# A change to a kernel

A Trainium2 kernel in Tile for eight cores. Each change is traced through the code before it is run; then its result is given, and at the end why.

## The inputs

From the reference program:

~~~python
kernel_name = 'mk_seq_preln_d1_jaxref_r8_a2981b'
_drawn_inputs = setup_float32
def setup_float32(seed: int=0):
    np.random.seed(seed)
    _w = jnp.asarray
    def _L0_attn_setup():
        import jax, jax.numpy as jnp
        import numpy as np
        D_K, D_MODEL, NUM_HEADS = (64, 128, 16)
        def _xavier(key, shape):
            fan_in, fan_out = (shape[-2], shape[-1])
            limit = float(np.sqrt(6.0 / (fan_in + fan_out)))
            return jax.random.uniform(key, shape, jnp.float32, -limit, limit)
        key = jax.random.key(0)
        kx, kq, kk, kv, ko = jax.random.split(key, 5)
        x = jax.random.normal(kx, (2, 256, D_MODEL), dtype=jnp.float32)
        w_q = _xavier(kq, (NUM_HEADS, D_MODEL, D_K))
        w_k = _xavier(kk, (NUM_HEADS, D_MODEL, D_K))
        w_v = _xavier(kv, (NUM_HEADS, D_MODEL, D_K))
        w_o = _xavier(ko, (NUM_HEADS * D_K, D_MODEL))
        return {'x': x, 'w_q': w_q, 'w_k': w_k, 'w_v': w_v, 'w_o': w_o}
    _L0_attn_in = _L0_attn_setup()
    def _L0_ffn_setup():
        import math
        import jax, jax.numpy as jnp
        import numpy as np
        B, S, D, F, E = (8, 256, 128, 512, 8)
        CAPACITY_FACTOR = 1.0
        key = jax.random.key(0)
        k1, k2, k3, k4 = jax.random.split(key, 4)
        x = jax.random.normal(k1, (B, S, D), dtype=jnp.float32)
        Wr = jax.random.normal(k2, (D, E), dtype=jnp.float32) * (1.0 / math.sqrt(D))
        W1 = jax.random.normal(k3, (E, D, F), dtype=jnp.float32) * (1.0 / math.sqrt(D))
        W2 = jax.random.normal(k4, (E, F, D), dtype=jnp.float32) * (1.0 / math.sqrt(F))
        return {'x': x, 'Wr': Wr, 'W1': W1, 'W2': W2}
    _L0_ffn_in = _L0_ffn_setup()
    _d = {'L0_attn_x': _L0_attn_in['x'], 'L0_attn_w_q': _L0_attn_in['w_q'], 'L0_attn_w_k': _L0_attn_in['w_k'], 'L0_attn_w_v': _L0_attn_in['w_v'], 'L0_attn_w_o': _L0_attn_in['w_o'], 'L0_ffn_Wr': _L0_ffn_in['Wr'], 'L0_ffn_W1': _L0_ffn_in['W1'], 'L0_ffn_W2': _L0_ffn_in['W2']}
    _x0 = _d['L0_attn_x']
    _d['L0_attn_x'] = jax.random.normal(jax.random.fold_in(jax.random.key(0), 1), (4, 1024, 128), dtype=_x0.dtype)
    del _x0
    return _d
def setup_float32(seed=0):
    import zlib
    import numpy as np
    out = dict(_drawn_inputs(seed))
    spreads = {}
    factors = {}
    for name, (base, spread) in spreads.items():
        noise = np.random.default_rng([zlib.crc32(name.encode()), seed]).standard_normal(out[name].shape)
        drawn = base * np.exp(spread * noise) if base else spread * noise
        out[name] = jnp.asarray(drawn.astype(out[name].dtype))
    for name, factor in factors.items():
        out[name] = (out[name] * factor).astype(out[name].dtype)
    return out
def setup_inputs():
    return {k: jnp.asarray(v).astype(jnp.bfloat16) for k, v in setup_float32(0).items()}
~~~

## The kernel

This version passes the check below.

~~~python
import numpy as np
import concourse.bass as bass
import concourse.tile as tile
from concourse import mybir
from concourse.libnrt import (
    PhysicalAddress,
    get_dma_mask_from_physical,
    logical_to_physical_core_id,
)
F32 = mybir.dt.float32
BF16 = mybir.dt.bfloat16
U32 = mybir.dt.uint32
ACTF = mybir.ActivationFunctionType
ALU = mybir.AluOpType
AX = mybir.AxisListType
POOL = mybir.EngineType.Pool
CHIP = [list(range(8))]
E_N = 8
CAP = 512.0
EPS = 1e-5
def input_shard_spec():
    return {"L0_attn_x": (("core_a", "core_b"), None, None)}
def route(arm, target_rank):
    rank = arm.logical % 8
    lg = arm.logical - rank + target_rank
    pd = logical_to_physical_core_id(lg, arm.node_id_4, trn_type="TRN2")
    pa = PhysicalAddress.from_phys(pd)
    mask = get_dma_mask_from_physical(arm.pa.phys, pd)
    return pa, mask
def popcount(x):
    return bin(x).count("1")
def kernel(tc, ins, outs):
    nc = tc.nc
    x_in = ins["L0_attn_x"]
    wq_in, wk_in, wv_in = ins["L0_attn_w_q"], ins["L0_attn_w_k"], ins["L0_attn_w_v"]
    wo_in = ins["L0_attn_w_o"]
    wr_in, w1_in, w2_in = ins["L0_ffn_Wr"], ins["L0_ffn_W1"], ins["L0_ffn_W2"]
    out = outs[0]
    with (
        tc.sbuf_pool(name="const", bufs=1) as cp,
        tc.sbuf_pool(name="work", bufs=2) as wp,
        tc.psum_pool(name="psS", bufs=3) as psS,
        tc.psum_pool(name="psM", bufs=1) as psM,
    ):
        xt = cp.tile([128, 8, 128], BF16, name="xt")
        for hf, eng in ((0, nc.sync), (1, nc.scalar)):
            eng.dma_start(
                out=xt[:, 4 * hf:4 * hf + 4, :],
                in_=x_in[0, 512 * hf:512 * hf + 512, :].rearrange("(p j) d -> p j d", j=4),
            )
        nc.scalar.preload_act_table_set("natural_log_exp_and_others")
        spid = nc.sync.partition_id()
        spar = spid % 2
        wk = cp.tile([128, 8, 64], BF16, name="wk")
        wq = cp.tile([128, 8, 64], BF16, name="wq")
        wv = cp.tile([128, 8, 64], BF16, name="wv")
        for t, src in ((wk, wk_in), (wq, wq_in), (wv, wv_in)):
            nc.sync.dma_start(out=t[:], in_=src[bass.ds(spar * 8, 8), :, :].rearrange("h d k -> d h k"))
        wo = cp.tile([128, 4, 128], BF16, name="wo")
        nc.sync.dma_start(out=wo[:], in_=wo_in[bass.ds(spar * 512, 512), :].rearrange("(g p) d -> p g d", p=128))
        tri = nc.inline_tensor(np.tril(np.ones((8, 8), np.float32), -1).copy(), name="tri8")
        prevm = cp.tile([1, 8], F32, name="prevm")
        nc.sync.dma_start(out=prevm[:], in_=tri[bass.ds(spid, 1), :])
        wr = cp.tile([128, 8], BF16, name="wr")
        nc.sync.dma_start(out=wr[:], in_=wr_in[:, :])
        w1 = cp.tile([128, E_N, 512], BF16, name="w1")
        w2 = cp.tile([128, E_N, 4, 128], BF16, name="w2")
        for g in range(2):
            es = slice(4 * g, 4 * g + 4)
            nc.sync.dma_start(out=w1[:, es], in_=w1_in[es, :, :].rearrange("e d f -> d e f"))
            nc.sync.dma_start(out=w2[:, es], in_=w2_in[es, :, :].rearrange("e (p t) d -> p e t d", t=4))
        w1v = w1[:].rearrange("d e (p t) -> d e t p", t=4)
        ppar = nc.gpsimd.partition_id() % 2
        ident = cp.tile([128, 128], BF16, name="ident")
        nc.gpsimd.memset(ident[:], 1.0)
        nc.gpsimd.affine_select(
            out=ident[:], in_=ident[:], compare_op=ALU.is_equal, fill=0.0, base=0,
            pattern=[[-1, 128]], channel_multiplier=1,
        )
        vaug = [cp.tile([128, 8, 2, 65], BF16, name=f"vaug{i}") for i in range(4)]
        for v in vaug:
            nc.gpsimd.memset(v[:, :, :, 64:65], 1.0)
        lst = cp.tile([128, 128], BF16, name="lst")
        nc.gpsimd.memset(lst[:], 1.0)
        nc.gpsimd.affine_select(
            out=lst[:], in_=lst[:], compare_op=ALU.is_gt, fill=0.0, base=0,
            pattern=[[1, 128]], channel_multiplier=-1,
        )
        iota8 = cp.tile([128, 8], F32, name="iota8")
        nc.gpsimd.iota(iota8[:], pattern=[[1, 8]], base=0, channel_multiplier=0, allow_small_or_imprecise_dtypes=True)
        epst = cp.tile([128, 1], F32, name="epst")
        nc.vector.memset(epst[:], EPS)
        ones_row = cp.tile([1, 128], F32, name="ones_row")
        nc.vector.memset(ones_row[:], 1.0)
        ones_col = cp.tile([128, 1], BF16, name="ones_col")
        nc.vector.memset(ones_col[:], 1.0)
        psend = cp.tile([128, 4, 128], BF16, name="psend")
        precv = cp.tile([128, 4, 128], BF16, name="precv")
        cnt_send = cp.tile([1, 8], F32, name="cnt_send")
        cnt_recv = cp.tile([1, 8, 8], F32, name="cnt_recv")
        osend = cp.tile([128, 4, 128], BF16, name="osend")
        orecv = cp.tile([128, 8, 4, 128], BF16, name="orecv")
        nc.gpsimd.memset(orecv[:], 0.0)
        mbank = psM.tile([128, 4, 256], F32, name="mbank")
        mctr = [0]
        def mslot(shape, dt, name):
            k = mctr[0] % 4
            mctr[0] += 1
            ap = mbank[:, k, :]
            if dt == BF16:
                ap = ap.bitcast(BF16)
            n = int(np.prod(shape[1:]))
            ap = ap[:shape[0], :n]
            if len(shape) == 3:
                ap = ap.rearrange("p (a b) -> p a b", a=shape[1])
            return ap
        xn = cp.tile([128, 8, 128], BF16, name="xn")
        xnT = [cp.tile([128, 512], BF16, name=f"xnT{i}") for i in range(2)]
        base = [cp.tile([128, 2, 128], F32, name=f"base{j}") for j in range(4)]
        for hf in range(2):
            st = wp.tile([128, 4, 6], F32, name="st")
            mv = wp.tile([128, 4, 2], F32, name="mv")
            for j in range(4):
                nc.vector.bn_stats(st[:, j, :], xt[:, 4 * hf + j, :])
            for j in range(4):
                nc.vector.bn_aggr(mv[:, j, :], st[:, j, :])
            lnv = wp.tile([128, 4], F32, name="lnv")
            rstd = wp.tile([128, 4], F32, name="rstd")
            nb = wp.tile([128, 4], F32, name="nb")
            nc.scalar.activation(lnv[:], mv[:, :, 1], ACTF.Ln, bias=epst[:])
            nc.scalar.activation(rstd[:], lnv[:], ACTF.Exp, scale=-0.5)
            nc.vector.scalar_tensor_tensor(nb[:], mv[:, :, 0], -1.0, rstd[:], op0=ALU.mult, op1=ALU.mult)
            for j in range(4):
                b = 4 * hf + j
                if j < 2:
                    nc.vector.tensor_scalar(
                        xn[:, b, :], xt[:, b, :], mv[:, j, 0:1], rstd[:, j:j + 1],
                        op0=ALU.subtract, op1=ALU.mult,
                    )
                else:
                    nc.scalar.activation(
                        xn[:, b, :], xt[:, b, :], ACTF.Identity, bias=nb[:, j:j + 1], scale=rstd[:, j:j + 1]
                    )
            tp = mslot([128, 4, 128], BF16, "tp")
            for j in range(4):
                nc.tensor.transpose(tp[:, j, :], xn[:, 4 * hf + j, :], ident[:])
            nc.vector.tensor_copy(xnT[hf][:].rearrange("d (j p) -> d j p", j=4), tp)
        for j in range(4):
            for hf in range(2):
                nc.gpsimd.tensor_tensor(base[j][:, hf], xt[:, 4 * hf + j], xn[:, 4 * hf + j], op=ALU.add)
        KT = [[cp.tile([128, 512], BF16, name=f"KT{i}_{c}") for c in range(2)] for i in range(4)]
        QT = [cp.tile([128, 2, 512], BF16, name=f"QT{i}") for i in range(4)]
        QL = [cp.tile([128, 2, 128], BF16, name=f"QL{i}") for i in range(4)]
        def hpw(w, hp):
            return w[:, 2 * hp:2 * hp + 2, :].rearrange("d h k -> d (h k)")
        def evac(eng, dst, src):
            if eng == "act":
                nc.scalar.copy(dst, src)
            else:
                nc.vector.tensor_copy(dst, src)
        def proj_kq(w, hp, dst, hf, q, eng="dve"):
            ps = mslot([128, 256], F32, "pj")
            nc.tensor.matmul(ps, lhsT=hpw(w, hp), rhs=xnT[hf][:, 256 * q:256 * q + 256], start=True, stop=True)
            evac(eng, dst[:, 256 * q:256 * q + 256], ps)
        def proj_v(hp, b, eng="dve"):
            ps = mslot([128, 2, 128], F32, "pv")
            for j in range(2):
                bb = b + j
                nc.tensor.matmul(
                    ps[:, j, :], lhsT=xnT[bb // 4][:, 128 * (bb % 4):128 * (bb % 4) + 128], rhs=hpw(wv, hp),
                    start=True, stop=True,
                )
            evac(eng, vaug[hp][:, b:b + 2, :, 0:64], ps.rearrange("p j (h k) -> p j h k", h=2))
        def last_q(hp):
            nc.gpsimd.tensor_copy(QL[hp][:, 0, :], QT[hp][:, bass.ds(ppar, 1), 384:512].rearrange("p o c -> p (o c)"))
            nc.gpsimd.tensor_copy(QL[hp][:, 1, :], QT[hp][:, bass.ds(1 - ppar, 1), 384:512].rearrange("p o c -> p (o c)"))
        def proj(hp):
            for hf in range(2):
                for q in range(2):
                    proj_kq(wk, hp, KT[hp][hf], hf, q)
                    yield 132
                for q in range(2):
                    proj_kq(wq, hp, QT[hp][:, hf], hf, q)
                    yield 132
            last_q(hp)
            for b in range(0, 8, 2):
                proj_v(hp, b)
                yield 132
        zb = [cp.tile([128, 512], BF16, name=f"zb{i}") for i in range(8)]
        rcs = cp.tile([128, 8, 8], F32, name="rcs")
        def qcols(hp, qb):
            if qb % 4 == 3:
                return QL[hp][:, qb // 4, :]
            return QT[hp][:, qb // 4, 128 * (qb % 4):128 * (qb % 4) + 128]
        def qk(hp, qb, kh):
            s = psS.tile([128, 2, 4, 128], F32, name="S", tag="S")
            q = qcols(hp, qb)
            for k in range(4):
                for i in range(2):
                    nc.tensor.matmul(
                        s[:, i, k, :], lhsT=KT[hp][kh][64 * i:64 * i + 64, 128 * k:128 * k + 128],
                        rhs=q[64 * i:64 * i + 64, :], start=True, stop=True,
                    )
            p = wp.tile([128, 2, 4, 128], BF16, name="P", tag="P", bufs=8)
            nc.scalar.activation(p[:], s[:], ACTF.Exp, scale=0.125)
            return p
        def pv(hp, qb, ps):
            o = mslot([128, 2, 65], F32, "O")
            for i in range(2):
                for kt in range(8):
                    nc.tensor.matmul(
                        o[:, i, :], lhsT=ps[kt // 4][:, i, kt % 4, :], rhs=vaug[hp][:, kt, i, :],
                        start=(kt == 0), stop=(kt == 7),
                    )
            rc = rcs[:, qb, 2 * hp:2 * hp + 2]
            nc.vector.reciprocal(rc, o[:, :, 64])
            nc.vector.tensor_tensor(
                zb[qb][:, 128 * hp:128 * hp + 128].rearrange("p (i k) -> p i k", i=2),
                o[:, :, 0:64], rc[:, :, None].to_broadcast([128, 2, 64]), op=ALU.mult,
            )
        part = [cp.tile([128, 2, 128], F32, name=f"part{j}") for j in range(3)]
        OH = cp.tile([128, 4, 8], BF16, name="OH")
        prob = cp.tile([128, 4], F32, name="prob")
        hres = cp.tile([128, 4, 128], F32, name="hres")
        hpre = cp.tile([128, 4, 128], F32, name="hpre")
        ysb = cp.tile([128, 4, 128], F32, name="ysb")
        def z_attn(qb, then=None):
            tp = mslot([128, 4, 128], BF16, "ztp")
            for g in range(4):
                nc.tensor.transpose(tp[:, g, :], zb[qb][:, 128 * g:128 * g + 128], ident[:])
            zT = wp.tile([128, 4, 128], BF16, name="zT")
            nc.vector.tensor_copy(zT[:], tp)
            yield 264
            yield None
            a = mslot([128, 128], F32, "attn")
            for g in range(4):
                nc.tensor.matmul(a, lhsT=zT[:, g, :], rhs=wo[:, g, :], start=(g == 0), stop=(g == 3))
            j, hf = qb % 4, qb // 4
            if j < 3:
                nc.vector.tensor_copy(part[j][:, hf, :], a)
            elif hf == 1:
                nc.vector.tensor_copy(psend[:, 3, :], a)
            else:
                nc.vector.tensor_tensor(hres[:, 3, :], a, hpre[:, 3, :], op=ALU.add)
            yield 264
            if then is not None:
                then()
        def moe(j, tail=False):
            if j < 3:
                nc.vector.tensor_tensor(hres[:, j, :], hpre[:, j, :], precv[:, j, :], op=ALU.add)
            h = hres[:, j, :]
            st = wp.tile([128, 6], F32, name="st2")
            mv = wp.tile([128, 2], F32, name="mv2")
            nc.vector.bn_stats(st[:], h)
            nc.vector.bn_aggr(mv[:], st[:])
            lnv = wp.tile([128, 1], F32, name="lnv2")
            rstd = wp.tile([128, 1], F32, name="rstd2")
            nc.scalar.activation(lnv[:], mv[:, 1:2], ACTF.Ln, bias=epst[:])
            nc.scalar.activation(rstd[:], lnv[:], ACTF.Exp, scale=-0.5)
            h2 = wp.tile([128, 128], BF16, name="h2")
            nc.vector.tensor_scalar(h2[:], h, mv[:, 0:1], rstd[:], op0=ALU.subtract, op1=ALU.mult)
            yield None
            yield None
            yield None
            tp = mslot([128, 128], BF16, "h2tp")
            nc.tensor.transpose(tp, h2[:], ident[:])
            h2T = wp.tile([128, 128], BF16, name="h2T")
            nc.vector.tensor_copy(h2T[:], tp)
            yield 66
            yield None
            lg = mslot([128, 8], F32, "lg")
            nc.tensor.matmul(lg, lhsT=h2T[:], rhs=wr[:], start=True, stop=True)
            lgs = wp.tile([128, 8], F32, name="lgs")
            nc.vector.tensor_copy(lgs[:], lg)
            mx = wp.tile([128, 8], F32, name="mx")
            nc.vector.max(mx[:], lgs[:])
            mi = wp.tile([128, 8], U32, name="mi")
            nc.vector.max_index(mi[:], mx[:], lgs[:])
            mif = wp.tile([128, 1], F32, name="mif")
            nc.vector.tensor_copy(mif[:], mi[:, 0:1])
            ohf = wp.tile([128, 8], F32, name="ohf")
            nc.vector.tensor_scalar(ohf[:], iota8[:], mif[:], None, op0=ALU.is_equal)
            nc.vector.tensor_copy(OH[:, j, :], ohf[:])
            nmx = wp.tile([128, 1], F32, name="nmx")
            nc.vector.tensor_scalar(nmx[:], mx[:, 0:1], -1.0, None, op0=ALU.mult)
            ex = wp.tile([128, 8], F32, name="ex")
            se = wp.tile([128, 1], F32, name="se")
            nc.scalar.activation(ex[:], lgs[:], ACTF.Exp, bias=nmx[:], accum_out=se[:])
            nc.vector.reciprocal(prob[:, j:j + 1], se[:])
            yield 30
            hs = {}
            def up(e):
                hs[e] = wp.tile([128, 4, 128], BF16, name="hs", tag="hs", bufs=5)
                for q in range(2):
                    ps = mslot([128, 2, 128], F32, "hT")
                    for t in range(2):
                        nc.tensor.matmul(ps[:, t, :], lhsT=w1v[:, e, 2 * q + t, :], rhs=h2T[:], start=True, stop=True)
                    dst = hs[e][:, 2 * q:2 * q + 2, :]
                    if tail and q == 1:
                        nc.scalar.activation(dst, ps, ACTF.Relu)
                    else:
                        nc.vector.tensor_scalar(dst, ps, 0.0, None, op0=ALU.max)
                    yield 132
            def down(e):
                y = mslot([128, 2, 128], F32, "y")
                for i in range(2):
                    for t in range(4):
                        nc.tensor.matmul(
                            y[:, i, :], lhsT=hs[e + i][:, t, :], rhs=w2[:, e + i, t, :],
                            start=(t == 0), stop=(t == 3),
                        )
                acc = ysb[:, j, :]
                for i in range(2):
                    if e + i == 0:
                        nc.vector.tensor_scalar(acc, y[:, 0, :], ohf[:, 0:1], None, op0=ALU.mult)
                    else:
                        nc.vector.scalar_tensor_tensor(
                            acc, y[:, i, :], ohf[:, e + i:e + i + 1], acc, op0=ALU.mult, op1=ALU.add
                        )
            for e in range(E_N):
                yield from up(e)
                if e % 2 == 0 and e >= 2:
                    down(e - 2)
                    yield 528
            down(6)
            yield 528
        bg = []
        def pump(budget):
            for it in bg:
                it[1] = False
            while budget > 0:
                live = [it for it in bg if not it[1]]
                if not live:
                    return
                for it in live:
                    if budget <= 0:
                        break
                    try:
                        c = next(it[0])
                        if c is None:
                            it[1] = True
                        else:
                            budget -= c
                    except StopIteration:
                        bg.remove(it)
        def drain(gen):
            for it in list(bg):
                if it[0] is gen:
                    for _ in gen:
                        pass
                    bg.remove(it)
        def add(gen):
            bg.append([gen, False])
            return gen
        PA = 4
        with tc.collective(
            replica_groups=CHIP,
            shared_outs=[precv[:], cnt_recv[:], orecv[:]],
            sems=PA + 2,
        ) as cc:
            s_cnt, s_out = cc.sems[PA], cc.sems[PA + 1]
            def send_pair(j):
                n = None
                for arm in tc.SwitchCoreId([POOL], n=256):
                    rank = arm.logical % 8
                    pa, mask = route(arm, rank ^ 1)
                    n = popcount(mask) if n is None else n
                    assert n == popcount(mask)
                    cc.remote_dma(
                        precv[:, j, :], psend[:, j, :], remote_sem=cc.sems[j],
                        pid=pa.pnc, routing_id=pa.rid, dma_engine_mask=mask,
                    )
                cc.wait_inc(cc.sems[j], n, acquire=[precv[:]])
            def pair_done(j):
                o = lambda t, r: t[:, bass.ds(r, 1), :].rearrange("p o d -> p (o d)")
                nc.gpsimd.tensor_copy(psend[:, j, :], o(part[j], 1 - ppar))
                nc.gpsimd.tensor_tensor(hpre[:, j, :], o(part[j], ppar), o(base[j], ppar), op=ALU.add)
                send_pair(j)
                add(moe(j))
            def last_pre():
                send_pair(3)
                nc.gpsimd.tensor_tensor(
                    hpre[:, 3, :], base[3][:, bass.ds(ppar, 1), :].rearrange("p o d -> p (o d)"), precv[:, 3, :],
                    op=ALU.add,
                )
            groups = []
            for hp in range(4):
                groups.append([(hp, 0, 0), (hp, 1, 0)])
                groups.append([(hp, 0, 1), (hp, 1, 1)])
                groups.append([(hp, 4, 0), (hp, 4, 1)])
            for qb in (5, 2, 6, 7, 3):
                for hp in range(4):
                    groups.append([(hp, qb, 0), (hp, qb, 1)])
            for q in range(2):
                proj_kq(wk, 0, KT[0][0], 0, q, "dve" if q == 0 else "act")
                proj_kq(wq, 0, QT[0][:, 0], 0, q, "dve" if q == 0 else "act")
            with tc.manual_schedule(engines={mybir.EngineType.PE}):
                P = {}
                pend = []
                gens = {}
                finished = {}
                def run_pv():
                    while pend:
                        hp, qb = pend.pop(0)
                        pv(hp, qb, (P.pop((hp, qb, 0)), P.pop((hp, qb, 1))))
                        finished[qb] = finished.get(qb, 0) + 1
                        if finished[qb] == 4:
                            then = None
                            if qb in (4, 5, 6):
                                then = (lambda j: (lambda: pair_done(j)))(qb - 4)
                            elif qb == 7:
                                then = last_pre
                            if qb != 3:
                                add(z_attn(qb, then))
                for gi, grp in enumerate(groups):
                    hp0 = grp[0][0]
                    if hp0 in gens:
                        drain(gens.pop(hp0))
                    if gi == 2:
                        pass
                    for u in grp:
                        P[u] = qk(*u)
                    if gi == 0:
                        for q in range(2):
                            proj_kq(wk, 0, KT[0][1], 1, q, "dve")
                        for b in range(0, 4, 2):
                            proj_v(0, b)
                    elif gi == 1:
                        for q in range(2):
                            proj_kq(wq, 0, QT[0][:, 1], 1, q, "dve")
                        last_q(0)
                        for b in range(4, 8, 2):
                            proj_v(0, b)
                    if gi % 3 == 1 and gi < 9:
                        hp = gi // 3 + 1
                        gens[hp] = add(proj(hp))
                    pump(200)
                    run_pv()
                    pump(500)
                    for u in grp:
                        if u[2] == 1:
                            pend.append((u[0], u[1]))
                run_pv()
            for _ in z_attn(3):
                pass
            add(moe(3, True))
            while bg:
                pump(10000)
            s4 = cp.tile([128, 8], BF16, name="s4")
            pj = cp.tile([128, 4, 8], BF16, name="pjx")
            sb = cp.tile([128, 4, 8], BF16, name="sbx")
            nc.vector.memset(pj[:, 0, :], 0.0)
            nc.vector.tensor_copy(pj[:, 1, :], OH[:, 0, :])
            nc.vector.tensor_tensor(pj[:, 2, :], pj[:, 1, :], OH[:, 1, :], op=ALU.add)
            nc.vector.tensor_tensor(pj[:, 3, :], pj[:, 2, :], OH[:, 2, :], op=ALU.add)
            nc.vector.tensor_tensor(s4[:], pj[:, 3, :], OH[:, 3, :], op=ALU.add)
            nc.vector.tensor_copy(sb[:], s4[:, None, :].to_broadcast([128, 4, 8]))
            cps = mslot([1, 8], F32, "cps")
            nc.tensor.matmul(cps, lhsT=ones_col[:], rhs=s4[:], start=True, stop=True)
            nc.vector.tensor_copy(cnt_send[:], cps)
            inc = cc.remote_dma_broadcast_einops(
                cnt_recv[:], cnt_send[:], remote_sem=s_cnt, repeat="R p f -> S p R f"
            )
            cc.wait_inc(s_cnt, inc, acquire=[cnt_recv[:]])
            off = cp.tile([1, 8], F32, name="off")
            cm = cp.tile([1, 8, 8], F32, name="cm")
            nc.vector.tensor_tensor(cm[:], cnt_recv[:], prevm[:, :, None].to_broadcast([1, 8, 8]), op=ALU.mult)
            nc.vector.tensor_reduce(off[:], cm[:].rearrange("o r e -> o e r"), axis=AX.X, op=ALU.add)
            off4 = cp.tile([1, 4, 8], F32, name="off4")
            nc.vector.tensor_copy(off4[:], off[:, None, :].to_broadcast([1, 4, 8]))
            rk = mslot([128, 4, 8], F32, "rk")
            rkf = rk.rearrange("p j e -> p (j e)")
            nc.tensor.matmul(rkf, lhsT=lst[:], rhs=sb[:].rearrange("p j e -> p (j e)"), start=True, stop=False)
            nc.tensor.matmul(rkf, lhsT=ident[:], rhs=pj[:].rearrange("p j e -> p (j e)"), start=False, stop=False)
            nc.tensor.matmul(rkf, lhsT=ones_row[:], rhs=off4[:].rearrange("p j e -> p (j e)"), start=False, stop=True)
            kp = cp.tile([128, 4, 8], F32, name="kp")
            nc.vector.scalar_tensor_tensor(kp[:], rk, CAP, OH[:], op0=ALU.is_lt, op1=ALU.mult)
            keep = cp.tile([128, 4], F32, name="keep")
            nc.vector.tensor_reduce(keep[:], kp[:], axis=AX.X, op=ALU.add)
            cf = cp.tile([128, 4], F32, name="cf")
            nc.vector.tensor_tensor(cf[:], keep[:], prob[:], op=ALU.mult)
            for j in range(4):
                nc.vector.scalar_tensor_tensor(
                    osend[:, j, :], ysb[:, j, :], cf[:, j:j + 1], hres[:, j, :], op0=ALU.mult, op1=ALU.add
                )
            for arm in tc.SwitchCoreId([POOL], n=256):
                rank = arm.logical % 8
                if rank == 0:
                    cnt = 0
                    for r in range(1, 8):
                        lg = arm.logical + r
                        ps_ = logical_to_physical_core_id(lg, arm.node_id_4, trn_type="TRN2")
                        cnt += popcount(get_dma_mask_from_physical(ps_, arm.pa.phys))
                    cc.wait_inc(s_out, cnt, acquire=[orecv[:]])
                else:
                    pa, mask = route(arm, 0)
                    cc.remote_dma(
                        orecv[:, rank], osend[:], remote_sem=s_out,
                        pid=pa.pnc, routing_id=pa.rid, dma_engine_mask=mask,
                    )
            ov = out[:, :, :].rearrange("b s d -> (b s) d").rearrange("(r p j) d -> p r j d", r=8, j=4)
            nc.sync.dma_start(out=ov[:, 0], in_=osend[:])
            nc.sync.dma_start(out=ov[:, 1:8], in_=orecv[:, 1:8])
~~~

## The check

Each version is built for the chip and then run in the instruction-level simulator with its race detector on. The run must end, and the outputs must be finite and agree with the reference within bounds. A version can fail by a data race, a semaphore race, a deadlock, NaN or inf, wrong values, a read of memory that it has not written, or a refusal by the build. The simulator fills memory that was never written with NaN and refuses most reads of bytes that still belong to an earlier tile. Tile gives a tile its slot at its first write; tiles of one tag take their slots in the order in which the code first writes them, while other ready work may be reordered; a deadlock over slots is found when the kernel is built. The race detector takes semaphore waits and drains, with what follows from them, as order. Queue order serves between TensorE's matmuls and transposes, except in the row-tile case below; on another engine it does not order a compute instruction's write after an earlier compute instruction's read, whatever the distance. It also counts as data races, when nothing orders them, two engines on one PSUM bank and 32-partition quadrant, reads included; two matmuls from different row tiles of one tiling mode into one bank and quadrant; and two Pool instructions in which different Q7 cores both read or both write the same 16 partitions, the cores being counted from each operand's start partition. A wait on an engine's compute instruction covers its earlier compute instructions. Most reads of SBUF or PSUM bytes last written under another tensor's name are refused, padding included.

## Change 1, to the kernel above

~~~diff
--- before.py
+++ after.py
@@ -16,6 +16,8 @@
 POOL = mybir.EngineType.Pool
 CHIP = [list(range(8))]
 E_N = 8
+S_BUFS, S_SPLIT, M_BUFS, GROUP = 5, True, 3, 2
+BUDGET = (200, 600)
 CAP = 512.0
 EPS = 1e-5
 def input_shard_spec():
@@ -39,8 +41,8 @@
     with (
         tc.sbuf_pool(name="const", bufs=1) as cp,
         tc.sbuf_pool(name="work", bufs=2) as wp,
-        tc.psum_pool(name="psS", bufs=3) as psS,
-        tc.psum_pool(name="psM", bufs=1) as psM,
+        tc.psum_pool(name="psS", bufs=S_BUFS) as psS,
+        tc.psum_pool(name="psM", bufs=M_BUFS) as psM,
     ):
         xt = cp.tile([128, 8, 128], BF16, name="xt")
         for hf, eng in ((0, nc.sync), (1, nc.scalar)):
@@ -101,19 +103,8 @@
         osend = cp.tile([128, 4, 128], BF16, name="osend")
         orecv = cp.tile([128, 8, 4, 128], BF16, name="orecv")
         nc.gpsimd.memset(orecv[:], 0.0)
-        mbank = psM.tile([128, 4, 256], F32, name="mbank")
-        mctr = [0]
         def mslot(shape, dt, name):
-            k = mctr[0] % 4
-            mctr[0] += 1
-            ap = mbank[:, k, :]
-            if dt == BF16:
-                ap = ap.bitcast(BF16)
-            n = int(np.prod(shape[1:]))
-            ap = ap[:shape[0], :n]
-            if len(shape) == 3:
-                ap = ap.rearrange("p (a b) -> p a b", a=shape[1])
-            return ap
+            return psM.tile(shape, dt, name=name, tag="M")[:]
         xn = cp.tile([128, 8, 128], BF16, name="xn")
         xnT = [cp.tile([128, 512], BF16, name=f"xnT{i}") for i in range(2)]
         base = [cp.tile([128, 2, 128], F32, name=f"base{j}") for j in range(4)]
@@ -193,16 +184,24 @@
                 return QL[hp][:, qb // 4, :]
             return QT[hp][:, qb // 4, 128 * (qb % 4):128 * (qb % 4) + 128]
         def qk(hp, qb, kh):
-            s = psS.tile([128, 2, 4, 128], F32, name="S", tag="S")
             q = qcols(hp, qb)
+            p = wp.tile([128, 2, 4, 128], BF16, name="P", tag="P", bufs=8)
+            if S_SPLIT:
+                s = [psS.tile([128, 4, 128], F32, name="S", tag="S")[:] for _ in range(2)]
+            else:
+                full = psS.tile([128, 2, 4, 128], F32, name="S", tag="S")
+                s = [full[:, 0], full[:, 1]]
             for k in range(4):
                 for i in range(2):
                     nc.tensor.matmul(
-                        s[:, i, k, :], lhsT=KT[hp][kh][64 * i:64 * i + 64, 128 * k:128 * k + 128],
+                        s[i][:, k, :], lhsT=KT[hp][kh][64 * i:64 * i + 64, 128 * k:128 * k + 128],
                         rhs=q[64 * i:64 * i + 64, :], start=True, stop=True,
                     )
-            p = wp.tile([128, 2, 4, 128], BF16, name="P", tag="P", bufs=8)
-            nc.scalar.activation(p[:], s[:], ACTF.Exp, scale=0.125)
+            if S_SPLIT:
+                for i in range(2):
+                    nc.scalar.activation(p[:, i], s[i], ACTF.Exp, scale=0.125)
+            else:
+                nc.scalar.activation(p[:], full[:], ACTF.Exp, scale=0.125)
             return p
         def pv(hp, qb, ps):
             o = mslot([128, 2, 65], F32, "O")
@@ -412,31 +411,31 @@
                                 then = last_pre
                             if qb != 3:
                                 add(z_attn(qb, then))
-                for gi, grp in enumerate(groups):
+                useq = [u for grp in groups for u in grp]
+                for gi in range(0, 64, GROUP):
+                    grp = useq[gi:gi + GROUP]
                     hp0 = grp[0][0]
                     if hp0 in gens:
                         drain(gens.pop(hp0))
                     if gi == 2:
-                        pass
-                    for u in grp:
-                        P[u] = qk(*u)
-                    if gi == 0:
                         for q in range(2):
                             proj_kq(wk, 0, KT[0][1], 1, q, "dve")
                         for b in range(0, 4, 2):
                             proj_v(0, b)
-                    elif gi == 1:
+                    elif gi == 4:
                         for q in range(2):
                             proj_kq(wq, 0, QT[0][:, 1], 1, q, "dve")
                         last_q(0)
                         for b in range(4, 8, 2):
                             proj_v(0, b)
-                    if gi % 3 == 1 and gi < 9:
-                        hp = gi // 3 + 1
+                    for u in grp:
+                        P[u] = qk(*u)
+                    if gi % 6 == 4 and gi // 6 < 3:
+                        hp = gi // 6 + 1
                         gens[hp] = add(proj(hp))
-                    pump(200)
+                    pump(BUDGET[0])
                     run_pv()
-                    pump(500)
+                    pump(BUDGET[1])
                     for u in grp:
                         if u[2] == 1:
                             pend.append((u[0], u[1]))
~~~

### Trace

1. The diff, in order.
 - Constants `S_BUFS=5, S_SPLIT=True, M_BUFS=3, GROUP=2, BUDGET=(200, 600)`.
 - PSUM pools: psS goes from 3 to 5 bufs, psM from 1 to 3.
 - `mbank` and its four hand-rotated 1 KiB slots go. `mslot` now returns a fresh psM tile of tag "M".
 - `qk`: the [128,2,4,128] score tile becomes two [128,4,128] tiles of tag "S". `p` is allocated earlier, and two Exp activations replace one.
 - Main loop: walks `useq` in steps of 2. The hp=0 projections move in front of `qk`, at gi 2 and 4. The proj trigger becomes `gi % 6 == 4`, and the pumps are 200 and 600.

2. PSUM space. One S tile is 4*128*4 = 2048 bytes, one bank, so five banks. The sum is 8 of 8. It fits exactly, and each matmul output stays within one bank.

3. Does the split score tile put two row tiles into one bank? `lhsT=KT[hp][kh][64 * i:64 * i + 64, ...]` puts i=0 on rows 0-63 and i=1 on rows 64-127. They write `s[i][:, k, :]`, and `s[0]` and `s[1]` are separate live tiles, hence separate banks. With five slots, a slot used for i=0 may next hold an i=1 tile. That new first matmul must wait for the release, which follows the Exp that read the old tile, and that Exp waited for the old row tile's matmuls. The two row tiles are ordered through ACT. Exp of `s[0]` may run while PE still writes `s[1]`, but those are different banks, which the Trainium skill's PSUM page gives as clean.

4. Exp operands. `p[:, i]` is [128,4,128] bf16 in SBUF and `s[i]` is the same shape in F32 PSUM. Both halves of P are written before `pv` reads `ps[kt // 4][:, i, kt % 4, :]`. Every byte of S is written by k = 0..3, each with `start=True`. A later start clears bits and not data, so finished columns survive.

5. Accumulation groups in M banks. In `pv`, the i=0 group ends at kt=7 before i=1 starts. `down` likewise finishes t=3 before the next i. `rkf` has start, middle, stop with no other group in its own bank. Formerly two slots shared a bank; now none do. bf16 transposes write tiles declared bf16, in unit-step even runs.

6. Can the three M slots block for ever? Each `mslot` user writes its tile and issues its evacuation before the next yield, so no generator holds an M tile across a yield. An evacuation's other needs are: hs slots in `up`, `acc` in `down`, `hpre[:, 3, :]` in z_attn(3). The last comes from Pool after `send_pair(3)`, which needs psend from z_attn(7), and after the peer's send into `precv[:, 3, :]` has arrived. The hs slots need counting, in step 9.

7. Loop order. `useq` holds 4*6 + 5*8 = 64 units, so `range(0, 64, 2)` covers all and gives the former pairs. Trips:
 - gi=0: (0,0,0),(0,1,0) use KT[0][0] and QT[0][:,0], projected before the loop.
 - gi=2: KT[0][1] and V blocks 0-3 are projected, then `qk` of (0,0,1),(0,1,1) reads KT[0][1]. Written first.
 - gi=4: QT[0][:,1], `last_q(0)`, V blocks 4-7, then `qk` of (0,4,0),(0,4,1) reads QT[0][:,1]. `run_pv` then takes (0,0),(0,1), with all eight V blocks written.
 - The triggers are gi = 4, 10, 16 for hp = 1, 2, 3, and `drain` comes at gi = 6, 12, 18, before each `qk`. Closed.

8. P slots. At gi=4, six P tiles are open before `run_pv` frees four. Elsewhere at most four are open. Eight slots suffice, and the pv that frees a slot precedes on PE any score matmul whose Exp needs it. Allocating `p` before `s` changes nothing, since a slot is given at first write.

9. Could two `moe` generators together need more than five "hs" tiles? One holds at most three (e-2, e-1, e). Two could reach six, so the pump is run by hand.
 - gi=22: z0 and z1 are added, 264 each, then None.
 - gi=24: z0 takes 264; z4 is added; z0 and z1 finish.
 - gi=26: z4 takes 264, then `pair_done(0)` adds moe0, first None.
 - gi=28: two Nones. gi=30: 66, None; then 30, up0, up1, first half of up2.
 - gi=32: second half of up2, down(0); z5 is added; up3, first half of up4.
 - gi=34: up4 ends, z5 264; down(2), `pair_done(1)` adds moe1, first half of up5.
 - gi=36: up5 ends, up6, down(4); moe1 has two Nones.
 - gi=38: up7, moe1's third None; then down(6) 528, moe1 66, moe0 ends.
 moe1 makes its first hs tile at gi=40, after moe0's last `down`. The sets never overlap.

10. The later generators. moe1: up0 at gi=40, z2 beside it, down(0) at 42, down(2) at 44, down(4) at 46, down(6) at 48. z6 is added at gi=48 and moe2 at gi=50, with its ups from gi=54. moe2 repeats moe0's timetable 24 units later and ends by gi=62. moe3 is added after the loop and runs alone. Five hs slots are enough.

11. Is each source written before a pumped reader in program order? part[0] and part[1] with hf=0 are written at gi=24. part[2] hf=0 comes from z2 by gi=42, before `pair_done(2)` at gi=50. z7 is added at gi=56 and calls `last_pre` in gi=58's second pump, before z_attn(3) reads `hpre[:, 3, :]` after the loop. Closed.

12. After `manual_schedule`, PE may reorder. M tiles are still first written in code order, so y of down(0) comes before up3's tile, and moe3 cannot fill the hs slots ahead of its downs. `cps` is evacuated before the collective counts, so it does not hold its bank for `rk`.

13. Engine legality. `mslot` tiles are read by VectorE or ScalarE only; Pool touches only SBUF. No vector instruction takes two PSUM tensors: `zb` pairs `o` with SBUF `rcs`, `kp` pairs `rk` with `OH`. Semaphores, sends and waits are untouched, and every core runs the same order.

14. Weighing. No fault was met. The riskiest new access is the reuse of an S bank by the other row tile, closed by the Exp between the two uses; next is hs pressure, closed by the hand count. The forecast is that it passes.

Verdict before the run: it passes the check (chance of passing: 88 in 100).

### Result

The version passed the check.

## Why change 1 passed

A near version read memory that it had not written, or went out of bounds:

~~~text
concourse.bass_interp.WorkerFailure: Worker process crashed during simulation: 1 (exit code 1), 2 (exit code 1), 3 (exit code 1), 4 (exit code 1), 5 (exit code 1), 6 (exit code 1), 7 (exit code 1), 8 (exit code 1)
Worker 1 raised RuntimeError: Attempt to read data for sbuf tensor vaug0_135 (id: 16) accessed memory that's partially uninitialized
(The other workers' errors are in this exception's `raised`, and on stderr.)
~~~

From that version to this one:

~~~diff
--- before.py
+++ after.py
@@ -17,6 +17,6 @@
 CHIP = [list(range(8))]
 E_N = 8
-S_BUFS, S_SPLIT, M_BUFS, GROUP = 2, False, 4, 1
-BUDGET = (100, 300)
+S_BUFS, S_SPLIT, M_BUFS, GROUP = 5, True, 3, 2
+BUDGET = (200, 600)
 CAP = 512.0
 EPS = 1e-5
~~~

`pv(hp, qb, ps)` loops `for kt in range(8)` over `rhs=vaug[hp][:, kt, i, :]`, so all eight V blocks must be written before the first pair runs. For hp=0, blocks 0 to 3 are projected at `gi == 2` and blocks 4 to 7 at `gi == 4`. These are absolute unit indices, and `run_pv` comes later in the same trip.

With `GROUP = 2`, trip gi=2 computes (0,0,1) and (0,1,1) and appends both pairs only after its own `run_pv`. The first pv runs in trip gi=4, behind `for b in range(4, 8, 2): proj_v(0, b)`.

With the near version's `GROUP = 1`, trip gi=2 holds only (0,0,1) and appends (0,0). Trip gi=3 then runs `pv(0, 0, ...)` before the gi=4 block is reached. Blocks 4 to 7 then hold only the memset ones in `v[:, :, :, 64:65]`, so columns 0 to 63 are unwritten. The message fits: `vaug0_135` "partially uninitialized". It does not name the reader, but this matmul in `pv` is the only instruction in the code that reads `vaug`.

The deciding rule comes from the code (program order of first write and read) and the message. The other differing constants (`S_BUFS`, `S_SPLIT`, `M_BUFS`, `BUDGET`) play no part in it; each alone was not run.

On a chip. No chip run of this version is shown, and a pass in the simulator leaves that open.

The trace in hindsight. Step 7 decided it: at gi=4 `run_pv` takes (0,0),(0,1) "with all eight V blocks written". The near version broke at the first of these, `pv(0, 0, ...)`, which it ran one trip earlier, at gi=3.

Step 8 is false in "Elsewhere at most four are open": gi=10, 16 and 22 also reach six, for example (1,0), (1,1) and (1,4) with both halves at gi=10. Eight slots still suffice.

Step 6's list of what an evacuation needs is incomplete: `zT`, `h2T` and `lgs` are also evacuation targets, in work tiles of two slots each. They block nothing, since by the pump count the readers of the tile two before are issued first.

The pump count of step 9, recounted, holds: moe0 runs down(6) at gi=38 and moe1's first hs tile comes at gi=40. The pass settles, for the simulator, the doubts over hs slots, the full eight PSUM banks and S-bank reuse across row tiles.

To carry over. When a loop's group size changes while one-time producers stay tied to fixed loop indices, find the first trip that consumes each one's output, and check that the producer runs before that read, in an earlier trip or earlier in the same trip.
